# Four-direction selective scan blocks, then channel attention and feed-forward layers, on images

A Trainium2 kernel in Tile, and a series of changes to it. Each change is traced through the code, then its result is given.

For each of layers 0 and 1 and each image pair, the kernel runs a convolution, four directional scans in blocks of 1024 columns and a gated tail, passing data between them through DRAM tiles. The main loop walks over scan tiles, and each iteration writes PE, VectorE, ScalarE and GpSimd work for neighbouring tiles. Convolutions, tails and weight loads are generators that `advance()` steps in between, with `holds` true while such a generator may have a `psM` tile open. The attention and feed-forward layers follow as threads that `run` interleaves by estimated times. The four engines in `MANUAL` keep the written order, while Tile assigns slots by tag and adds the semaphores between engines and DMAs.

## The inputs

The reference program's inputs, by name, type and shape:

~~~text
x: float32 [4, 64, 64, 96]
L0_conv_in_proj_w: float32 [384, 96]
L0_conv_conv_w: float32 [192, 1, 3, 3]
L0_conv_conv_b: float32 [192]
L0_conv_x_proj_w: float32 [4, 38, 192]
L0_conv_dt_w: float32 [4, 192, 6]
L0_conv_dt_b: float32 [4, 192]
L0_conv_A_logs: float32 [768, 16]
L0_conv_Ds: float32 [768]
L0_conv_ln_w: float32 [192]
L0_conv_ln_b: float32 [192]
L0_conv_out_proj_w: float32 [96, 192]
L1_conv_in_proj_w: float32 [384, 96]
L1_conv_conv_w: float32 [192, 1, 3, 3]
L1_conv_conv_b: float32 [192]
L1_conv_x_proj_weight: float32 [4, 38, 192]
L1_conv_dt_projs_weight: float32 [4, 192, 6]
L1_conv_dt_projs_bias: float32 [4, 192]
L1_conv_A_logs: float32 [768, 16]
L1_conv_Ds: float32 [768]
L1_conv_ln_gamma: float32 [192]
L1_conv_ln_beta: float32 [192]
L1_conv_out_proj_w: float32 [96, 192]
L2_attn_Wqkv: float32 [96, 288]
L2_attn_bqkv: float32 [288]
L2_attn_Wff: float32 [96, 96]
L2_attn_bff: float32 [96]
L2_ffn_W1: float32 [384, 96]
L2_ffn_b1: float32 [384]
L2_ffn_W2: float32 [96, 384]
L2_ffn_b2: float32 [96]
L3_attn_Wqkv: float32 [96, 288]
L3_attn_bqkv: float32 [288]
L3_attn_Wff: float32 [96, 96]
L3_attn_bff: float32 [96]
L3_ffn_W1: float32 [384, 96]
L3_ffn_b1: float32 [384]
L3_ffn_W2: float32 [96, 384]
L3_ffn_b2: float32 [96]
~~~

## The kernel

This version passes the check below. Parts that the changes do not touch are left out, as marked.

~~~python
from contextlib import ExitStack
import concourse.bass as bass
import concourse.tile as tile
from concourse import mybir
from concourse.masks import make_identity
from concourse._compat import with_exitstack
F32 = mybir.dt.float32
F16 = mybir.dt.float16
BF16 = mybir.dt.bfloat16
F8 = mybir.dt.float8e5
AF = mybir.ActivationFunctionType
ALU = mybir.AluOpType
C = 96
D = 192
N = 16
R = 6
K = 4
HW = 64
L = HW * HW
T = 512
NT = L // T
TB = 1024
NTB = L // TB
J = 3
NG = 2
GN = N // NG
MANUAL = {mybir.EngineType.PE, mybir.EngineType.DVE, mybir.EngineType.Activation, mybir.EngineType.Pool}
POOL_N = (1, 4, 7, 10, 13)
@with_exitstack
def kernel_body(ctx: ExitStack, tc: tile.TileContext, ins, out, layers=(0, 1, 2, 3)):
    nc = tc.nc
    NB = out.shape[0]
    wp = ctx.enter_context(tc.tile_pool(name="wp", bufs=1))
    sp = ctx.enter_context(tc.tile_pool(name="sp", bufs=1))
    ps = ctx.enter_context(tc.tile_pool(name="ps", bufs=1, space=bass.MemoryType.PSUM))
    dr = ctx.enter_context(tc.tile_pool(name="dr", bufs=1, space=bass.MemoryType.DRAM))
    def st(shape, dtype, tag, bufs, name=None):
        return sp.tile(shape, dtype, tag=tag, name=name or tag, bufs=bufs)
    def psB():
        return ps.tile([128, TB], F32, tag="psB", name="psB", bufs=2)
    def psY():
        return ps.tile([128, TB], F32, tag="psY", name="psY", bufs=1)
    def psM(shape):
        return ps.tile(shape, F32, tag="psM", name="psM", bufs=2)
    def rep(shape, name):
        return st(shape, F32, "rep", 11, name)
    def flow(shape, name, dtype=F32):
        return st(shape, dtype, "flow", 6, name)
    def part(shape, name):
        return st(shape, F32, "part", 4, name)
    def wide(shape, name):
        return st(shape, F32, "wide", 4, name)
    def thin(shape, name):
        return st(shape, F32, "thin", 3, name)
    def small(shape, name, dtype=F32):
        return st(shape, dtype, name, 2, name)
    ident = wp.tile([128, 128], F32, tag="ident", name="ident")
    make_identity(nc, ident)
    mhalf = wp.tile([128, 32], F32, tag="mhalf", name="mhalf")
    nc.vector.memset(mhalf, -0.5)
    fourth = wp.tile([128, 8], F32, tag="fourth", name="fourth")
    nc.vector.memset(fourth, 0.25)
    gmat = wp.tile([C, C], F32, tag="gmat", name="gmat")
    nc.sync.dma_start(gmat, ins["c_gmat"])
    hmask = wp.tile([C, C], F32, tag="hmask", name="hmask")
    nc.sync.dma_start(hmask, ins["c_hmask"])
    m32 = thin([128, 32], "m32")
    nc.vector.tensor_add(m32, ident[:, 0:32], ident[:, 32:64])
    nc.vector.tensor_add(m32, m32, ident[:, 64:96])
    nc.vector.tensor_add(m32, m32, ident[:, 96:128])
    sel = wp.tile([96, N, 128], BF16, tag="sel", name="sel")
    for i in range(2):
        for h in range(2):
            nc.vector.tensor_copy(
# ... lines 75 to 77 left out
    ident8 = wp.tile([128, 128], F8, tag="ident8", name="ident8")
    nc.vector.tensor_copy(ident8, ident, saturate=False)
    fold = wp.tile([128, 64], F32, tag="fold", name="fold")
    nc.vector.tensor_add(fold, ident[:, 0:64], ident[:, 64:128])
    minus = wp.tile([96, 2 * N], BF16, tag="minus", name="minus")
    nc.vector.tensor_scalar_mul(minus, m32[0:96], -1.0)
    def per_channel(name, cols, src, tag):
        t = wp.tile([128, J, cols], F32, tag=tag, name=tag)
        for i in range(2):
            nc.sync.dma_start(t[64 * i : 64 * i + 64], src.rearrange("(j c) k -> c j k", c=64))
        return t
    def scan_weights(li):
        p = f"L{li}_"
        a = wp.tile([128, K, J, N // 2], F32, tag=p + "a", name=p + "a")
# ... lines 92 to 96 left out
                        ins[p + "alog"][k].rearrange("(j c) (q h) -> h j c q", c=64, h=2)[h, j],
                    )
        nc.scalar.activation(a, a, AF.Exp)
        nc.vector.tensor_scalar_mul(a, a, -1.0)
        return {"a": a, "dtb": per_channel("dtb", K, ins[p + "dtb"], p + "dtb"),
                "ds": per_channel("ds", K, ins[p + "ds"], p + "ds")}
    W = {}
    def conv_weights(li):
        p = f"L{li}_"
        w = {"cb": per_channel("cb", 1, ins[p + "cb"], p + "cb")}
        wf = w["wf"] = st([C, 9, D], F32, "wf", 1)
        nc.sync.dma_start(wf, ins[p + "cw"].partition_broadcast(C))
        wx = st([C, D], F32, "wx", 1)
        nc.sync.dma_start(wx, ins[p + "win"][:, 0:D])
        wz = w["wz"] = st([C, D], F32, "wz", 1)
        nc.sync.dma_start(wz, ins[p + "win"][:, D:])
        w["join"] = lambda: nc.vector.tensor_mul(wf, wf, wx.unsqueeze(1).broadcast_to([C, 9, D]))
        return w
    def skips(li):
        dsum = small([128, J, 1], "dsum")
        nc.vector.reduce_sum(dsum, W[li]["ds"], axis=mybir.AxisListType.X)
        dg = W[li]["dg"] = st([128, J, 128], F32, "dg", 1)
        for j in range(J):
            nc.scalar.activation(dg[:, j, :], ident, AF.Copy, scale=dsum[:, j, :])
    def tail_weights(li):
        p = f"L{li}_"
        lnw, lnb = (per_channel(n, 1, ins[p + n], p + n) for n in ("lnw", "lnb"))
        ow = st([128, J, C], F32, "w1", 1, "ow")
        for i in range(2):
            nc.sync.dma_start(ow[64 * i : 64 * i + 64], ins[p + "ow"].rearrange("(j c) o -> c j o", c=64))
        return {"ow": ow, "lnw": lnw, "lnb": lnb}
    def mlp_weights():
        at = [li for li in layers if li >= 2]
        n = max(len(at), 1)
        w1 = st([C, n, 4 * C], F8, "wz", 1, "w1q")
        b1f = st([128, n, 3], F32, "b1f", 1)
        held = st([128, n * (6 * C + 1) + n * 3 * C // 4], F32, "wf", 1, "pj")
        pj = held[:, 0 : n * (6 * C + 1)].rearrange("p (n c) -> p n c", n=n)
        w2 = held[:, n * (6 * C + 1) :].bitcast(F8).rearrange("p (n m c) -> p n m c", n=n, m=3)
        def quantized(q, src, shape):
            t = wide(shape, "wq")
            nc.sync.dma_start(t, src)
            yield False
            yield False
            nc.vector.tensor_copy(q, t, saturate=False)
# ... lines 142 to 152 left out
            nc.vector.tensor_copy(b1f[:, a], b1)
            b2 = small([128, C], "b2q", F8)
            yield from quantized(b2, ins[p + "b2"].partition_broadcast(128), [128, C])
            nc.vector.tensor_copy(pj[:, a, 5 * C + 1 :], b2)
            W[li] = {"pj": pj[0 : C + 1, a], "w1": w1[:, a], "w2": w2[:, a], "b1f": b1f[:, a],
                     "b2f": pj[:, a, 5 * C + 1 :]}
    MORE = 2
    eps = wp.tile([128, 1], F32, tag="eps", name="eps")
    nc.vector.memset(eps, 1e-5)
    def conv_pieces(w, xin, xc, zg, done):
        norms = []
        def part_of(n):
            xb = wide([C, T], "xb")
            nc.sync.dma_start(xb, xin[n // NT][:, n % NT * T : (n % NT + 1) * T])
            return xb
        xbs = [part_of(n) for n in range(3)]
        yield False
        yield False
        for i in range(2):
            stats = small([C, NT, 6], "gst")
            for t in range(NT):
                if t:
                    yield False
                nc.vector.bn_stats(stats[:, t, :], xbs.pop(0))
                if i * NT + t + 3 < 2 * NT:
                    xbs.append(part_of(i * NT + t + 3))
            mv = small([C, 2], "gmv")
            nc.vector.bn_aggr(mv, stats)
            yield False
            pm = psM([C, 1])
            nc.tensor.matmul(pm, gmat, mv[:, 0:1], start=True, stop=True)
            yield True
            mean = small([C, 1], "gmean")
            nc.vector.tensor_copy(mean, pm)
            dev = small([C, 1], "gdev")
            nc.vector.tensor_sub(dev, mv[:, 0:1], mean)
            nc.vector.tensor_mul(dev, dev, dev)
            nc.vector.tensor_add(dev, dev, mv[:, 1:2])
            yield False
            pv = psM([C, 1])
            nc.tensor.matmul(pv, gmat, dev, start=True, stop=True)
            yield True
            t = small([C, 1], "grs")
            nc.vector.tensor_scalar_add(t, pv, 1e-5)
            scale = small([C, 1], f"gscale{i}")
            nc.gpsimd.tensor_tensor(scale, t, mhalf[0:C, 0:1], ALU.pow)
            yield False
            shift = small([C, 1], f"gshift{i}")
            nc.vector.scalar_tensor_tensor(shift, mean, -1.0, scale, ALU.mult, ALU.mult)
            norms.append((scale, shift))
        if "join" in w:
            w.pop("join")()
        rows = T // HW
        def load(t):
            pads = []
            for i in range(2):
                r0, r1 = t * rows - 1, (t + 1) * rows + 1
                lo, hi = max(r0, 0), min(r1, HW)
                pad = wide([C, rows + 2, HW + 2], "pad")
                nc.vector.memset(pad[:, :, 0:1], 0.0)
                nc.vector.memset(pad[:, :, HW + 1 : HW + 2], 0.0)
                if lo > r0:
                    nc.vector.memset(pad[:, 0, 1 : HW + 1], 0.0)
                if hi < r1:
                    nc.vector.memset(pad[:, rows + 1, 1 : HW + 1], 0.0)
                inner = pad[:, lo - r0 : hi - r0, 1 : HW + 1]
                nc.sync.dma_start(inner, xin[i][:, lo * HW : hi * HW].rearrange("p (r c) -> p r c", c=HW))
                pads.append((pad, inner))
            return pads
        done.append(now[0])
        coming = load(0)
        for t in range(NT):
            pads, coming = coming, None
            yield False
            for i in range(2):
                nc.scalar.activation(pads[i][1], pads[i][1], AF.Identity, bias=norms[i][1], scale=norms[i][0])
            yield False
            for j in range(J):
                px = psM([128, T])
                for tap in range(9):
                    for i in range(2):
                        nc.tensor.matmul(
# ... lines 235 to 237 left out
                        )
                    yield MORE if tap < 8 else True
                xo = thin([128, T], "xo")
                nc.scalar.activation(xo, px, AF.Silu, bias=w["cb"][:, j, :])
                pz = psM([128, T])
                for i in range(2):
                    nc.tensor.matmul(
                        pz[64 * i : 64 * i + 64], w["wz"][:, 64 * j : 64 * j + 64],
                        pads[i][0][:, 1 : 1 + rows, 1 : 1 + HW], start=True, stop=True,
                    )
                zo = thin([128, T], "zo")
                nc.scalar.activation(zo, pz, AF.Silu)
                nc.sync.dma_start(xc[:, j, t * T : (t + 1) * T], xo)
                nc.sync.dma_start(zg[:, j, t * T : (t + 1) * T], zo)
                if j == J - 1 and t + 1 < NT:
                    coming = load(t + 1)
                if j == J - 1:
                    done[0] += 1
                yield False
    def tail_pieces(w, units, y, zg, xin, xout, tokens):
        U = 256
        def load(t):
            tt = slice(t * U, (t + 1) * U)
            yu, zu = (wide([128, J, U], n) for n in ("yu", "zu"))
            nc.sync.dma_start(yu, y[:, :, tt])
            nc.sync.dma_start(zu, zg[:, :, tt])
            return yu, zu
        coming = None
        for t in units:
# ... lines 267 to 313 left out
            def normalize(q):
                for i in range(2):
                    c = 2 * q + i
                    nc.scalar.activation(
                        yn[:, q, :, i, :], yt[:, q, i], AF.Identity, bias=nb[:, c : c + 1], scale=rstd[:, c : c + 1]
                    )
            def back(q):
                pn = psM([128, J, 128])
                for j in range(J):
                    nc.tensor.transpose(pn[:, j, :], yn[:, q, j].rearrange("p i c -> p (i c)"), ident)
                return pn
            def scaled(pn):
                for j in range(J):
                    nc.scalar.activation(
                        pn[:, j, :], pn[:, j, :], AF.Identity, bias=w["lnb"][:, j, :], scale=w["lnw"][:, j, :]
                    )
            def gate(q, pn):
                g = zu[:, :, q * 128 : (q + 1) * 128]
                nc.vector.tensor_mul(g, pn, g)
# ... lines 333 to 335 left out
            normalize(1)
            yield True
            scaled(pn0)
            pn1 = back(1)
            yield True
            scaled(pn1)
            yield True
            gate(0, pn0)
            n = units.index(t) + 1
            if n < len(units) and units[n] * U < flushed(y):
                coming = load(units[n])
            yield True
            gate(1, pn1)
            yield True
            if tokens:
                xo = thin([128, 2, 2, C], "xn")
                pos = []
                for i in range(2):
                    half = slice(64 * i, 64 * i + 64)
                    pos.append(psM([128, 2, 128]))
                    for q in range(2):
                        tok = slice(q * 128, (q + 1) * 128)
                        o = pos[i][:, q, 0:C]
                        nc.tensor.matmul(o, xr[:, i, tok], ident[0:C, 0:C], start=True, stop=False)
                        for j in range(J):
                            nc.tensor.matmul(o, zu[half, j, tok], w["ow"][half, j, :], start=False, stop=(j == J - 1))
                    yield True
                for i in range(2):
                    nc.scalar.copy(xo[:, i], pos[i][:, :, 0:C])
                    nc.sync.dma_start(xout[i][tt].rearrange("(q p) c -> p q c", p=128), xo[:, i])
                ready[0] = t + 1
            else:
                xo = thin([C, 2, U], "xn")
                pos = []
                for i in range(2):
                    half = slice(64 * i, 64 * i + 64)
                    pos.append(psM([C, U]))
                    nc.tensor.matmul(pos[i], ident[0:C, 0:C], xr[:, i, :], start=True, stop=False)
                    for j in range(J):
                        nc.tensor.matmul(pos[i], w["ow"][half, j, :], zu[half, j, :], start=False, stop=(j == J - 1))
                    yield True
                for i in range(2):
                    nc.scalar.copy(xo[:, i, :], pos[i])
                    nc.sync.dma_start(xout[i][:, tt], xo[:, i, :])
            yield False
    def pieces(li, k, t):
        if li == 0:
            if k in (0, 2):
                tt = t if k == 0 else NTB - 1 - t
                img = lambda v: v[:, tt * TB : (tt + 1) * TB]
                view = lambda v: v if k == 0 else v[:, ::-1]
# ... lines 387 to 389 left out
            cols = TB // HW
            tt = t if k == 1 else NTB - 1 - t
            img = lambda v: v.rearrange("p (h w) -> p h w", w=HW)[:, :, tt * cols : (tt + 1) * cols]
            def view(v):
                v = v.rearrange("p h w -> p w h")
                return v if k == 1 else v[:, ::-1, ::-1]
# ... lines 396 to 403 left out
        def by_row(r):
            return (
                lambda v: v.rearrange("p (a i b j) -> p i a b j", i=s, j=s, b=HW // s)[:, r],
                lambda o: o.rearrange("p (a b i j) -> p i a b j", i=s, j=s, b=HW // s)[:, r],
            )
        def by_band(a):
            return (
                lambda v: v.rearrange("p (a i b j) -> p a b i j", i=s, j=s, b=HW // s)[:, a],
                lambda o: o.rearrange("p (a b i j) -> p a b i j", i=s, j=s, b=HW // s)[:, a],
            )
        def resumed(py, v):
            v = v.rearrange("p (a i b j) -> p a b i j", i=s, j=s, b=HW // s)
            return [(py[:, a * TB // n : (a + 1) * TB // n], v[:, a]) for a in range(n)]
        return img, [by_row(r) for r in range(s)] if s < n else [by_band(a) for a in range(n)], resumed
    def imaged(li, k, v):
        return v.rearrange("p (h w) -> p h w", h=HW) if li == 0 and k in (1, 3) else v
    def prepare(ph, k, t):
# ... lines 421 to 427 left out
        def weights():
            if li not in W:
                W[li] = scan_weights(li)
            if t == 0 and k == 0 and "dg" not in W[li]:
                skips(li)
            if t == 0:
                xp = st([128, J, 76], F32, "xp", 1)
                nc.sync.dma_start(xp, ins[f"L{li}_xp"][k])
                dtw = st([76, J, 128], F32, "dtw", 1)
                nc.sync.dma_start(dtw[64:76], ins[f"L{li}_dtw"][k])
                order[0] = (xp, dtw)
        def load(j):
            if k == 0:
                xs.append(st([128, TB], F32, "xs", 3))
                nc.sync.dma_start(xs[j], img(xcd[ph][:, j, :]))
                return
            r = imaged(li, k, st([128, TB], F32, "delta", 3, "xraw"))
            nc.sync.dma_start(r, img(xcd[ph][:, j, :]))
            raws.append(r)
        def permute(j):
            xs.append(st([128, TB], F32, "xs", 3))
            for src, dst in views:
                nc.scalar.copy(dst(xs[j]), src(raws[j]))
        def project(s, j):
            if j == 0:
                pps.append(psM([76, T]))
            nc.tensor.matmul(
                pps[s], order[0][0][:, j, :], xs[j][:, halves[s]], start=(j == 0), stop=(j == J - 1)
            )
        def rows(s):
            if s == 0:
                p["parts"] = st([96, TB], BF16, "spB", 2)
                p["bc"] = dr.tile([4 * N, TB], F32, tag="bc", name="bc", bufs=2)
            rests.append(thin([76, T], "proj"))
            nc.scalar.copy(rests[s], pps[s])
            nc.sync.dma_start(p["bc"][:, halves[s]], rests[s][0 : 4 * N])
        def cut(s, q):
            of = taken.pop(s) if q else pps[s][0 : 2 * N]
            nc.scalar.copy(p["parts"][32 * q : 32 * q + 32, halves[s]], of)
        def take(s, q):
            of = taken[s] = psM([2 * N, T])
            part = slice(0, 32 * q + 32)
            nc.tensor.matmul(of, ident[0 : 2 * N, 0 : 2 * N], rests[s][0 : 2 * N], start=True, stop=False)
            nc.tensor.matmul(of, minus[part], p["parts"][part, halves[s]], start=False, stop=True)
        def steps(s, j):
            pds.append(psM([128, T]))
            nc.tensor.matmul(
                pds[-1], order[0][1][64:76, j, :], rests[s][64:76], start=True, stop=True
            )
        def biased(s, j):
            if s == 0:
                deltas.append(st([128, TB], F32, "delta", 3))
            nc.scalar.activation(
                deltas[j][:, halves[s]], pds[J * s + j], AF.Identity, bias=W[li]["dtb"][:, j, k : k + 1]
            )
        def softplus():
            for j in range(J):
                nc.scalar.activation(deltas[j], deltas[j], AF.Softplus)
        def inputs(j):
            nc.gpsimd.tensor_mul(xs[j], deltas[j], xs[j])
        def twice(key, j, i, h):
            if i == 0 and h == 0:
                p[key][j] = [st([128, TB], F32, "dup", 12, key[:-1]) for _ in range(2)]
            of = (deltas if key == "deltas" else xs)[j]
            nc.sync.dma_start(p[key][j][i][64 * h : 64 * h + 64], of[64 * i : 64 * i + 64])
        plan = {}
        def at(place, what, *arg):
            plan.setdefault(place, []).append((what, *arg))
# ... lines 496 to 521 left out
    def rows_of(at, g):
        first = (at * NG + g) * J * GN
        out = []
        for n in range(g * GN, (g + 1) * GN):
            for v in (0, 1):
                if v or n in POOL_N:
                    out.append((first + n - g * GN - (7 if v else 9), at, v, n))
        return sorted(out)
    def spread(task):
        _, at, v, n = task
        r = reps[at, v, n] = rep([128, TB], "crep" if v else "brep")
        row = 2 * N * v + N * (n % 2) + n - n % 2
        for h in range(2):
            nc.sync.dma_start(r[64 * h : 64 * h + 64], made[at]["bc"][row + h].partition_broadcast(64))
    def begin(i):
        at, g, j, n = tiles[i]
        f = flow([128, TB + 1], "f")
        pb = psB()
        if n in POOL_N:
            nc.gpsimd.tensor_mul(f[:, 1:], made[at]["dus"][j][n % 2], reps[at, 0, n])
        else:
            decays(i, f[:, 1:])
        scanned[i] = (pb, f)
    def row(i):
        at, g, j, n = tiles[i]
        if n not in POOL_N:
            for s in range(2):
                ss = slice(s * T, (s + 1) * T)
                nc.tensor.matmul(
                    scanned[i][0][:, ss], sel[:, n, :], made[at]["parts"][:, ss], start=True, stop=True
                )
    def decays(i, out):
        at, g, j, n = tiles[i]
        ph, k, t = blocks[at]
        nc.scalar.activation(
            out, made[at]["deltas"][j][n % 2], AF.Exp, scale=W[phases[ph][0]]["a"][:, k, j, n // 2 : n // 2 + 1]
        )
    def product(i):
        at, g, j, n = tiles[i]
        if n not in POOL_N:
            nc.vector.tensor_mul(scanned[i][0], scanned[i][0], made[at]["dus"][j][n % 2])
# ... lines 563 to 575 left out
    def weigh(i):
        at, g, j, n = tiles[i]
        f = scanned[i][1]
        nc.gpsimd.tensor_mul(f[:, 0:TB], f[:, 1:], reps[at, 1, n])
    def recall(i):
        at, g, j, n = tiles[i]
        ph, k, t = blocks[at]
        sums[at, j] = imaged(phases[ph][0], k, part([128, TB], "yold"))
        nc.sync.dma_start(sums[at, j], made[at]["img"]((yd if k else xcd)[ph][:, j, :]))
    def resume(i):
        at, g, j, n = tiles[i]
        ph, k, t = blocks[at]
        py = sums[at, g, j] = psY()
        old = sums.pop((at, j))
        of = W[phases[ph][0]]["dg"][:, j, :] if g == 0 and k == 0 else ident
        if g == 0 and k:
            parts = made[at]["resumed"](py, old)
        else:
            parts = [(py[:, s * T : (s + 1) * T], old[:, s * T : (s + 1) * T]) for s in range(2)]
        banks = len(parts) * T // TB
        for m, (o, v) in enumerate(parts):
            nc.tensor.matmul(o, of, v, start=(m % banks == 0), stop=False)
    def gather(i):
        at, g, j, n = tiles[i]
        py = sums[at, g, j]
        two = [scanned.pop(e)[1] for e in (i - 1, i)]
        for s in range(2):
            ss = slice(s * T, (s + 1) * T)
            for e in range(2):
                nc.tensor.matmul(
                    py[64 * e : 64 * e + 64, ss], fold, two[e][:, ss],
                    start=False, stop=(n == g * GN + GN - 1),
                )
# ... lines 609 to 620 left out
    Q = TB // 128
    class Step:
        def __init__(self, engine, us, take=(), give=(), wait=(), mark=None, forks=()):
            self.engine, self.us, self.take, self.give = engine, us, take, give
            self.wait, self.mark, self.forks = wait, mark, forks
    def run(threads, pools):
        busy, marks = {}, {}
        pools = {tag: [[0.0, slot] for slot in slots] for tag, slots in pools.items()}
        state = [[0.0, order, thread, next(thread), {}] for order, thread in enumerate(threads)]
        def start(s):
            at, step = max(s[0], busy.get(s[3].engine, 0.0)), s[3]
            for m in step.wait:
                if m not in marks:
                    return None
                at = max(at, marks[m])
            for tag in step.take:
                if not pools[tag]:
                    return None
                at = max(at, min(free for free, _ in pools[tag]))
            return at
        while state:
            at, _, s = min((a, s[1], s) for s in state if (a := start(s)) is not None)
            step, got = s[3], []
            for tag in step.take:
                got.append(min(pools[tag], key=lambda slot: slot[0]))
                pools[tag].remove(got[-1])
                s[4][tag] = got[-1]
            got = [slot[1] for slot in got]
            s[0] = at + step.us + (0.4 if step.engine == "PE" else 0.15)
            if step.engine:
                busy[step.engine] = at + step.us
            for tag in step.give:
                pools[tag].append([s[0], s[4].pop(tag)[1]])
            if step.mark:
                marks[step.mark] = s[0]
            state += [[s[0], s[1] + (m + 1) / 100, f, next(f), {}] for m, f in enumerate(step.forks)]
            try:
                s[3] = s[2].send(got[0] if len(got) == 1 else got)
            except StopIteration:
                state.remove(s)
    def normed(xt, ones):
        held = yield Step("DVE", 2.0, take=("stats",))
        ts = held[:, 0 : 6 * Q].rearrange("p (q h s) -> p q h s", h=2, s=3)
        for q in range(Q):
            nc.vector.bn_stats(ts[:, q].rearrange("p h s -> p (h s)"), xt[:, q, :])
        yield Step("POOL", 3.4)
        dif, tot, dev, rs, rstd, nb = (held[:, m * Q : m * Q + Q] for m in range(6, 12))
        nc.gpsimd.tensor_sub(dif, ts[:, :, 0, 1], ts[:, :, 1, 1])
        nc.gpsimd.tensor_add(tot, ts[:, :, 0, 1], ts[:, :, 1, 1])
        nc.gpsimd.tensor_add(dev, ts[:, :, 0, 2], ts[:, :, 1, 2])
        nc.gpsimd.tensor_mul(dif, dif, dif)
        nc.gpsimd.tensor_scalar(dev, dev, 1.0 / C, 1e-5, ALU.mult, ALU.add)
        nc.gpsimd.tensor_mul(dif, dif, fourth[:, 0:Q])
        nc.gpsimd.tensor_add(rs, dev, dif)
        nc.gpsimd.tensor_tensor(rstd, rs, mhalf[:, 0:Q], ALU.pow)
        nc.gpsimd.tensor_mul(tot, tot, rstd)
        to = yield Step("ACT", 3.9, take=("tn",) if ones else ("quants",))
        tn = to if ones else to[:, 3, 0 : Q * C].rearrange("p (q c) -> p q c", c=C)
        if ones:
            nc.gpsimd.memset(tn[:, :, C : C + 1], 1.0)
        nc.scalar.activation(nb, tot, AF.Copy, scale=-0.5)
        for q in range(Q):
            nc.scalar.activation(
                tn[:, q, 0:C], xt[:, q, :], AF.Identity, bias=nb[:, q : q + 1], scale=rstd[:, q : q + 1],
                **({} if ones else {"saturate": False})
            )
        pn = yield Step("PE", 1.5 if ones else 1.0, take=("psB",), give=("stats",))
        pn = pn[0 : C + ones]
        for q in range(Q):
            nc.tensor.matmul(
                pn[:, q * 128 : (q + 1) * 128], tn[:, q, :], ident if ones else ident8, start=True, stop=True
            )
        return to, pn
    def gram(b, li, t, xt, pg):
        tn, pn = yield from normed(xt, 1)
        tT = yield Step("ACT", 1.0, take=("tT",), give=("psB",))
        nc.scalar.copy(tT, pn)
        yield Step("PE", 1.1, take=("G",), give=("tn",))
        for q in range(Q):
            nc.tensor.matmul(pg, tn[:, q, :], tn[:, q, :], start=(q == 0), stop=(q == Q - 1))
        yield Step("DVE", 0.3, give=("G",), mark=("gram", b, li, t))
        if (b, li) not in begun:
            begun.add((b, li))
            nc.vector.tensor_copy(grams[b], pg)
        else:
            nc.vector.tensor_add(grams[b], pg, grams[b])
        return tT
    def attention(b, pg):
        for li in ends:
# ... lines 710 to 712 left out
            def product(rows, lhsT, rhs):
                nc.tensor.matmul(pg[0:rows, 0:C], lhsT, rhs, start=True, stop=True)
                return pg[0:rows, 0:C]
            yield Step("PE", 0.4, take=("G",), wait=[("gram", b, li, t) for t in range(NTB)])
            p = product(C + 1, grams[b], wk)
            yield Step("ACT", 0.3)
# ... lines 719 to 733 left out
    def attended(b, li, xt, tT):
        tag, n = ("psB", Q) if b < NB - 2 else ("psM", Q // 2)
        yield Step(None, 0.0, wait=(("mm", b, li),))
        for a in range(0, Q, n):
            po = yield Step("PE", 0.18 * n, take=(tag,), give=("tT",) if a + n == Q else ())
            po = (po if n == Q else late(po)).rearrange("p (q c) -> p q c", c=128)
            for q in range(n):
                o = (a + q) * 128
                nc.tensor.matmul(po[:, q, 0:C], tT[:, o : o + 128], mixed[b], start=True, stop=True)
            yield Step("DVE", 1.0 if n == Q else 0.65, give=(tag,))
            nc.vector.tensor_add(xt[:, a : a + n, :], po[:, :, 0:C], xt[:, a : a + n, :])
    def feed_forward(key, w, xt):
        quants, pn = yield from normed(xt, 0)
        yield Step("DVE", 1.25, give=("psB",))
        tq, hq = quants[0:C, 0], quants[:, 1:]
        nc.vector.tensor_copy(tq, pn, saturate=False)
        def hidden(m):
            ph = yield Step("PE", 0.7, take=("psB",))
            for h in range(2):
                hh = slice(h * T, (h + 1) * T)
                nc.tensor.matmul(ph[:, hh], w["w1"][:, m * 128 : (m + 1) * 128], tq[:, hh], start=True, stop=True)
            h16 = yield Step("ACT", 1.0, take=("h16",), give=("psB",))
            nc.scalar.copy(h16, ph)
            yield Step("DVE", 0.6)
            nc.vector.tensor_scalar(h16, h16, w["b1f"][:, m : m + 1], 0.0, ALU.add, ALU.max)
            yield Step("DVE", 0.9, give=("h16",), mark=("hq", *key, m))
            nc.vector.tensor_copy(hq[:, m, :], h16, saturate=False)
        def outer(h):
            tag = "O" if key[0] < NB - 2 else "psM"
            pz = yield Step("PE", 1.0, take=(tag,))
            pz = (pz if tag == "O" else late(pz)).rearrange("p (q c) -> p q c", c=128)
            for q in range(4):
                a = 4 * h + q
                for m in range(3):
                    nc.tensor.matmul(
                        pz[:, q, 0:C], hq[:, m, a * 128 : (a + 1) * 128], w["w2"][:, m, :],
                        start=(m == 0), stop=(m == 2),
                    )
            o16 = yield Step("ACT", 0.5, take=("o16",), give=(tag,), mark=("o", *key, h))
            nc.scalar.copy(o16, pz[:, :, 0:C])
            yield Step("POOL", 0.95)
            nc.gpsimd.tensor_add(o16, o16, w["b2f"].unsqueeze(1).broadcast_to([128, 4, C]))
            yield Step("POOL", 0.95, give=("o16",), mark=("x", *key, h))
            xb = xt[:, 4 * h : 4 * h + 4, :]
            nc.gpsimd.tensor_add(xb, o16, xb)
        yield Step(None, 0.0, forks=[hidden(m) for m in range(3)])
        yield Step(None, 0.0, wait=[("hq", *key, m) for m in range(3)], forks=[outer(h) for h in range(2)])
        yield Step(None, 0.0, give=("quants",), wait=[("o", *key, h) for h in range(2)])
        yield Step(None, 0.0, wait=[("x", *key, h) for h in range(2)])
    def quarter(b, t, pg):
        fresh = [("tail", 4 * t + 3)] if b >= NB - 2 else []
        xt = yield Step(None, 4.0, take=("xt",), wait=fresh)
        nc.sync.dma_start(xt, xtd[b][t * TB : (t + 1) * TB].rearrange("(a p) c -> p a c", p=128))
        for m, li in enumerate(ends):
            if m == 0:
                tT = yield from gram(b, li, t, xt, pg)
            yield from attended(b, li, xt, tT)
            yield from feed_forward((b, li, t), W[li], xt)
            if m + 1 < len(ends):
                tT = yield from gram(b, ends[m + 1], t, xt, pg)
        yield Step(None, 3.0, give=("xt",))
        nc.sync.dma_start(out[b, t * TB : (t + 1) * TB].rearrange("(a p) c -> p a c", p=128), xt)
    def late(m, banks={}):
        if m not in banks:
            banks[m] = psM([128, T])
        return banks[m]
    ends, begun = [li for li in layers if li >= 2], set()
    grams = [st([C + 1, C + 1], F32, "gram", NB) for _ in range(NB)]
    mixed = [st([C + 1, C], F32, "mm", NB) for _ in range(NB)]
    pairs = NB // 2
    last = max(li for li in layers if li < 2)
    phases = [(li, pair) for li in (0, 1) if li in layers for pair in range(pairs)]
    xcd, zgd, yd = (
        [dr.tile([128, J, L], F32, tag=f"{n}{ph}", name=f"{n}{ph}") for ph in range(len(phases))]
        for n in ("xcd", "zgd", "yd")
    )
    xd = {(li, b): dr.tile([C, L], F32, tag=f"xd{li}{b}", name=f"xd{li}{b}") for li in (0, 1) for b in range(NB)}
    xtd = [dr.tile([L, C], F32, tag=f"xtd{b}", name=f"xtd{b}") for b in range(NB)]
    xof = {b: ins["x"][b] for b in range(NB)}
    xins = []
    for li, pair in phases:
        two = (2 * pair, 2 * pair + 1)
        xins.append([xof[b] for b in two])
        xof.update({b: xd[li, b] for b in two})
    done, ready = [[0] for _ in phases], [0]
    cw, tw = {}, {}
    def conv(ph):
        li = phases[ph][0]
        if li not in cw:
            cw[li] = conv_weights(li)
        yield from conv_pieces(cw[li], xins[ph], xcd[ph], zgd[ph], done[ph])
    def flushed(y):
        return L if y is not yd[-1] else max(0, (now[0] - 8) // per - (len(blocks) - NTB)) * TB
    def tail(ph, units=range(L // 256)):
        li, pair = phases[ph]
        if li not in tw:
            tw[li] = tail_weights(li)
        yield from tail_pieces(
            tw[li], units, yd[ph], zgd[ph], xins[ph],
            [xtd[2 * pair + i] if li == last else xd[li, 2 * pair + i] for i in range(2)], li == last
        )
    def behind(ph):
        if ph == 0:
            yield from convs[0]
        if ph + 1 < len(phases) and ph == 0:
            yield from conv(1)
        if ph > 0:
            yield from tail(ph - 1)
            if ph + 1 < len(phases):
                yield from conv(ph + 1)
        if ph + 1 == len(phases):
            yield from mlp_weights()
            yield from tail(ph, range(rest))
    blocks = [(ph, k, t) for ph in range(len(phases)) for k in range(K) for t in range(NTB)]
    tiles = [(at, g, j, n) for at in range(len(blocks)) for g in range(NG) for j in range(J)
             for n in range(g * GN, (g + 1) * GN)]
    per = NG * J * GN
    made, reps, sums, states, scanned, order = {}, {}, {}, {}, {}, [None]
    end = len(tiles)
    now, rest = [0], (L - TB) // 256
    with tc.manual_schedule(engines=MANUAL):
        convs = [conv(0)]
        while done[0][0] < TB // T:
            next(convs[0])
        made[0], plan, kept = prepare(*blocks[0])
        if len(phases) > pairs:
            W[phases[-1][0]] = scan_weights(phases[-1][0])
        for place in sorted(plan):
            for what, *arg in plan[place]:
                what(*arg)
        aside, holds, todo = None, False, {}
        def advance():
            nonlocal aside, holds
            holds = next(aside, None) if aside is not None else None
            if holds is None:
                aside = None
        def late_by(i, ph):
            if done[0][0] < NT:
                return True
            if ph + 1 == len(phases) or len(done[ph + 1]) < 2:
                return False
            start, goal = done[ph + 1][1], ((ph + 1) * K * NTB - 2) * per
            return done[ph + 1][0] * (goal - start) < NT * (i - start)
        rows = [row for at in range(len(blocks)) for g in range(NG) for row in rows_of(at, g)]
        for i in range(-9, end + 4):
            while rows and rows[0][0] <= i:
                spread(rows.pop(0))
            if 0 <= i + 7 < end and tiles[i + 7][1] == 0 and tiles[i + 7][3] == 0:
                recall(i + 7)
            if 0 <= i + 2 < end:
                begin(i + 2)
            if 0 <= i - 3 < end and tiles[i - 3][3] % GN == GN - 1:
                flush(i - 3)
            if 0 <= i - 2 < end and tiles[i - 2][3] % 2:
                gather(i - 2)
            if 0 <= i + 2 < end:
                row(i + 2)
            if 0 <= i < end:
                scan(i)
            if 0 <= i + 2 < end and tiles[i + 2][3] in POOL_N:
                decays(i + 2, scanned[i + 2][0])
            if 0 <= i + 1 < end:
                product(i + 1)
            if 0 <= i < end:
                weigh(i)
            at, place = divmod(i, per)
            now[0] = i
            if 0 <= i < end:
                if place == 4 and at % (K * NTB) == 0:
                    while aside is not None:
                        advance()
                    aside = behind(blocks[at][0])
                plan = at + 1 < len(blocks)
                if plan:
                    if place == 0:
                        made[at + 1], nexts, kept = prepare(*blocks[at + 1])
                        for later, tasks in nexts.items():
                            todo[i + later] = todo.get(i + later, []) + tasks
                    ph1, k1, t1 = blocks[at + 1]
                    if place == min(nexts):
                        need = (t1 + 1) * TB // T if k1 == 0 else NT
                        while done[ph1][0] < need:
                            advance()
                    if place == kept[0]:
                        while holds:
                            advance()
                for what, *arg in todo.pop(i, ()):
                    what(*arg)
                if aside is not None and not (plan and place in kept):
                    advance()
                    if holds == MORE and late_by(i, blocks[at][0]):
                        advance()
            if 0 <= i - 2 < end and tiles[i - 2][3] % GN == 0:
                resume(i - 2)
        now[0] = end + per
        def remaining():
            nonlocal aside
            t = 0
            while t < L // 256:
                while t < ready[0]:
                    yield Step(None, 5.0 * (t + 1 == ready[0]), mark=("tail", t))
                    t += 1
                yield Step(None, 0.9)
                if aside is None:
                    aside = tail(len(phases) - 1, range(rest, L // 256))
                advance()
        bank = psY()
        pg = bank[0 : C + 1, 0 : C + 1]
        def several(n, shape, dtype, tag, bufs, name):
            return [st(shape, dtype, tag, bufs, name) for _ in range(n)]
        spare = flow([128, TB], "spare")
        pools = {
# ... lines 946 to 949 left out
            "h16": several(2, [128, TB], F16, "spB", 2, "h16"),
            "stats": [spare[:, 96 * m : 96 * m + 96] for m in range(6)],
            "o16": [spare[:, 576 + 192 * m : 768 + 192 * m].bitcast(F16).rearrange("p (q c) -> p q c", c=C) for m in range(2)],
            "psB": [psB(), psB()], "psM": [0, 1], "G": [None], "O": [bank[:, T:]],
        }
        threads = [remaining()]
        for b in range(NB):
            threads += [quarter(b, t, pg) for t in range(NTB)] + [attention(b, pg)]
        run(threads, pools)
def lay_out(inputs):
# ... lines 960 to 1008 left out
def build(a, layers=(0, 1, 2, 3)):
# ... lines 1010 to 1013 left out
    aps = {
        k: nc.dram_tensor(f"in_{k}", v.shape, mybir.dt.from_np(v.dtype), kind="ExternalInput").ap()
        for k, v in a.items()
    }
    out = nc.dram_tensor("out_0", (a["x"].shape[0], L, C), F32, kind="ExternalOutput").ap()
# ... lines 1019 to 1021 left out
def kernel(**inputs):
    from concourse.bass_utils import run_bass_kernel_spmd as run
    a = lay_out(inputs)
    nc, arrays = build(a)
    r = run(nc, [arrays], core_ids=[0])
    return r.results[0]["out_0"].reshape(a["x"].shape[0], HW, HW, C)
~~~

## The check

Each version is built for the chip and then run in the instruction-level simulator with its race detector on. The run must end, and the outputs must be finite and agree with the reference within bounds. A version can fail by a data race (a PSUM bank conflict among them), a semaphore race, a deadlock, NaN or inf, wrong values, a read of memory that it has not written, or a refusal by the build. The simulator fills memory that was never written with NaN and refuses most reads of bytes that still belong to an earlier tile. Tile gives a tile its slot at its first write; tiles of one tag take their slots in the order in which the code first writes them, while other ready work may be reordered; a deadlock over slots is found when the kernel is built.

## Change 1, to the kernel above

~~~diff
--- before.py
+++ after.py
@@ -348,20 +348,19 @@
             gate(1, pn1)
             yield True
             if tokens:
+                po = psM([128, 2, 2, 128])
                 xo = thin([128, 2, 2, C], "xn")
-                pos = []
                 for i in range(2):
                     half = slice(64 * i, 64 * i + 64)
-                    pos.append(psM([128, 2, 128]))
                     for q in range(2):
                         tok = slice(q * 128, (q + 1) * 128)
-                        o = pos[i][:, q, 0:C]
+                        o = po[:, i, q, 0:C]
                         nc.tensor.matmul(o, xr[:, i, tok], ident[0:C, 0:C], start=True, stop=False)
                         for j in range(J):
                             nc.tensor.matmul(o, zu[half, j, tok], w["ow"][half, j, :], start=False, stop=(j == J - 1))
                     yield True
+                nc.scalar.copy(xo, po[:, :, :, 0:C])
                 for i in range(2):
-                    nc.scalar.copy(xo[:, i], pos[i][:, :, 0:C])
                     nc.sync.dma_start(xout[i][tt].rearrange("(q p) c -> p q c", p=128), xo[:, i])
                 ready[0] = t + 1
             else:
~~~

The change gathers the token branch of `tail_pieces` into one `psM` tile `po` holding both images and evacuates it with a single `nc.scalar.copy`. Two things are to be checked: whether each of the four accumulation groups in `po` is complete before the next `start=True` reaches its bank, and whether `po`, held across the `yield True` points, leaves the other `psM` users a slot in time.

`po = psM([128, 2, 2, 128])` is 512 fp32 per partition, one whole 2 KiB bank, shared by four groups of four matmuls. Each group opens with `start=True` on the `xr` matmul and ends at `j == J - 1` before the next opens. By the Trainium skill's page on PSUM a start clears the bank's written bits and leaves the data, so finished sums survive it.

`psM` has two slots and `po` takes one, so one stays for other users across the yields. That place holds.

What decides is the row tile. `half` is 0:64 for image 0 and 64:128 for image 1, so the `zu`/`ow` matmuls come first from row tile 0, then from row tile 64. Image 0 ends on columns 128:224 and image 1 continues on 256:352: other columns, same bank, all four quadrants. That page leaves it to software to keep row tiles apart in one bank. Between them stand one `xr` matmul and a `yield True`; the only reader of `po` comes after both images, so nothing tells PE that image 0's matmuls are complete. The two writes collide.

Verdict: it fails with a data race.

Result: the version failed with a data race.

~~~text
PsumBankConflict: PSUM bank conflict (core 0): PE WRITE(psM_39955) and the earlier PE WRITE(psM_39955) both use PSUM bank 0, partitions 0-31, and nothing orders them: the earlier instruction is PE instruction #15476 and engine PE is only synchronized with PE instructions through #15452. PSUM collision: two Tensor Engine matmuls from different row tiles (stationary operands at SBUF partitions 0 and 64, tiling mode 64x128) write the same PSUM bank quadrant (partitions 0-127 and 0-127) without ordering. The PE array runs different row tiles of one tiling mode concurrently; on trn2 this is NRT error 1004 (PSUM_COLLISION) at 4 or more fp32 columns per matmul and silently wrong sums at 1-2 columns. Order the two with a semaphore wait, or put them on different banks. (neuron-cc's scheduler fences such pairs, in a pass concourse does not run; Tile serializes the accesses to each PSUM bank.)
[cut]
~~~

## Change 2, to the kernel above

~~~diff
--- before.py
+++ after.py
@@ -162,7 +162,7 @@
     def conv_pieces(w, xin, xc, zg, done):
         norms = []
         def part_of(n):
-            xb = wide([C, T], "xb")
+            xb = thin([C, T], "xb")
             nc.sync.dma_start(xb, xin[n // NT][:, n % NT * T : (n % NT + 1) * T])
             return xb
         xbs = [part_of(n) for n in range(3)]
~~~

The change moves the `xb` statistics tiles of `conv_pieces` from the four-slot `wide` tag to the three-slot `thin` tag. Two things are to be checked: whether each refill by `part_of` takes a slot whose earlier reader can already finish, and whether the `proj` tiles that `rows` writes can get a `thin` slot while `xb` tiles await their `bn_stats` across yields.

`xbs = [part_of(n) for n in range(3)]` primes three tiles, and `thin` has 3 slots. Each `nc.vector.bn_stats(stats[:, t, :], xbs.pop(0))` then ends one tile, and the following `part_of` takes its slot, so the refills have their reader written ahead of them. Until 13 of the 16 parts are read, every yield leaves all three slots held.

`conv(0)` is past its statistics before the first block, but `conv(1)` runs as `aside` during phase 0, where each block's `rows` writes two `proj` tiles by `nc.scalar.copy(rests[s], pps[s])`. At the `kept` places the regular `advance()` of `aside` is skipped. The copy therefore meets three held slots, and the next `bn_stats` is written iterations later.

The `MANUAL` engines keep written order. ACT stops at the copy, with later `decays` behind it. PE's `take` and `steps` need `rests[s]`, and later `row` matmuls stand behind them. DVE's `product` needs `row`, and `bn_stats` stands behind `product`. The copy waits for a slot, the slot for `bn_stats`, and `bn_stats` for the copy.

Verdict: it deadlocks.

Result: the version deadlocked.

~~~text
DeadlockException: Deadlock detected!
Tile dtw_3531 (needed by I-3532, InstDMACopy from kernel.py::437) is waiting for a slot of tag 'dtw' (without tag= or offset=, a tile's tag is its name) of pool 'sp' (bufs=1); all of that tag's slots are held by dtw_498.
Tile xr_13752 (needed by I-13753, InstDMACopy from kernel.py::280) is waiting for a slot of tag 'xr' (without tag= or offset=, a tile's tag is its name) of pool 'sp' (bufs=1); all of that tag's slots are held by xr_13289.
Tile wf_19088 (needed by I-19089, InstDMACopy from kernel.py::108) is waiting for a slot of tag 'wf' (without tag= or offset=, a tile's tag is its name) of pool 'sp' (bufs=1); all of that tag's slots are held by wf_133.
[cut]
~~~

## Change 3, to the kernel above

~~~diff
--- before.py
+++ after.py
@@ -58,8 +58,6 @@
     make_identity(nc, ident)
     mhalf = wp.tile([128, 32], F32, tag="mhalf", name="mhalf")
     nc.vector.memset(mhalf, -0.5)
-    fourth = wp.tile([128, 8], F32, tag="fourth", name="fourth")
-    nc.vector.memset(fourth, 0.25)
     gmat = wp.tile([C, C], F32, tag="gmat", name="gmat")
     nc.sync.dma_start(gmat, ins["c_gmat"])
     hmask = wp.tile([C, C], F32, tag="hmask", name="hmask")
@@ -106,7 +104,7 @@
         w = {"cb": per_channel("cb", 1, ins[p + "cb"], p + "cb")}
         wf = w["wf"] = st([C, 9, D], F32, "wf", 1)
         nc.sync.dma_start(wf, ins[p + "cw"].partition_broadcast(C))
-        wx = st([C, D], F32, "wx", 1)
+        wx = wide([C, D], "wx")
         nc.sync.dma_start(wx, ins[p + "win"][:, 0:D])
         wz = w["wz"] = st([C, D], F32, "wz", 1)
         nc.sync.dma_start(wz, ins[p + "win"][:, D:])
@@ -162,7 +160,7 @@
     def conv_pieces(w, xin, xc, zg, done):
         norms = []
         def part_of(n):
-            xb = wide([C, T], "xb")
+            xb = thin([C, T], "xb")
             nc.sync.dma_start(xb, xin[n // NT][:, n % NT * T : (n % NT + 1) * T])
             return xb
         xbs = [part_of(n) for n in range(3)]
@@ -219,7 +217,6 @@
                 nc.sync.dma_start(inner, xin[i][:, lo * HW : hi * HW].rearrange("p (r c) -> p r c", c=HW))
                 pads.append((pad, inner))
             return pads
-        done.append(now[0])
         coming = load(0)
         for t in range(NT):
             pads, coming = coming, None
@@ -348,20 +345,19 @@
             gate(1, pn1)
             yield True
             if tokens:
+                po = psM([128, 2, 2, 128])
                 xo = thin([128, 2, 2, C], "xn")
-                pos = []
                 for i in range(2):
                     half = slice(64 * i, 64 * i + 64)
-                    pos.append(psM([128, 2, 128]))
                     for q in range(2):
                         tok = slice(q * 128, (q + 1) * 128)
-                        o = pos[i][:, q, 0:C]
+                        o = po[:, i, q, 0:C]
                         nc.tensor.matmul(o, xr[:, i, tok], ident[0:C, 0:C], start=True, stop=False)
                         for j in range(J):
                             nc.tensor.matmul(o, zu[half, j, tok], w["ow"][half, j, :], start=False, stop=(j == J - 1))
                     yield True
+                nc.scalar.copy(xo, po[:, :, :, 0:C])
                 for i in range(2):
-                    nc.scalar.copy(xo[:, i], pos[i][:, :, 0:C])
                     nc.sync.dma_start(xout[i][tt].rearrange("(q p) c -> p q c", p=128), xo[:, i])
                 ready[0] = t + 1
             else:
@@ -659,19 +655,18 @@
             except StopIteration:
                 state.remove(s)
     def normed(xt, ones):
-        held = yield Step("DVE", 2.0, take=("stats",))
+        held = yield Step("DVE", 3.1, take=("stats",))
         ts = held[:, 0 : 6 * Q].rearrange("p (q h s) -> p q h s", h=2, s=3)
         for q in range(Q):
             nc.vector.bn_stats(ts[:, q].rearrange("p h s -> p (h s)"), xt[:, q, :])
-        yield Step("POOL", 3.4)
         dif, tot, dev, rs, rstd, nb = (held[:, m * Q : m * Q + Q] for m in range(6, 12))
-        nc.gpsimd.tensor_sub(dif, ts[:, :, 0, 1], ts[:, :, 1, 1])
-        nc.gpsimd.tensor_add(tot, ts[:, :, 0, 1], ts[:, :, 1, 1])
-        nc.gpsimd.tensor_add(dev, ts[:, :, 0, 2], ts[:, :, 1, 2])
-        nc.gpsimd.tensor_mul(dif, dif, dif)
-        nc.gpsimd.tensor_scalar(dev, dev, 1.0 / C, 1e-5, ALU.mult, ALU.add)
-        nc.gpsimd.tensor_mul(dif, dif, fourth[:, 0:Q])
-        nc.gpsimd.tensor_add(rs, dev, dif)
+        nc.vector.tensor_sub(dif, ts[:, :, 0, 1], ts[:, :, 1, 1])
+        nc.vector.tensor_add(tot, ts[:, :, 0, 1], ts[:, :, 1, 1])
+        nc.vector.tensor_add(dev, ts[:, :, 0, 2], ts[:, :, 1, 2])
+        nc.vector.scalar_tensor_tensor(dif, dif, C / 4, dif, ALU.mult, ALU.mult)
+        nc.vector.tensor_add(dev, dev, dif)
+        nc.vector.tensor_scalar(rs, dev, 1.0 / C, 1e-5, ALU.mult, ALU.add)
+        yield Step("POOL", 1.9)
         nc.gpsimd.tensor_tensor(rstd, rs, mhalf[:, 0:Q], ALU.pow)
         nc.gpsimd.tensor_mul(tot, tot, rstd)
         to = yield Step("ACT", 3.9, take=("tn",) if ones else ("quants",))
@@ -773,9 +768,9 @@
             nc.scalar.copy(o16, pz[:, :, 0:C])
             yield Step("POOL", 0.95)
             nc.gpsimd.tensor_add(o16, o16, w["b2f"].unsqueeze(1).broadcast_to([128, 4, C]))
-            yield Step("POOL", 0.95, give=("o16",), mark=("x", *key, h))
+            yield Step("DVE", 0.65, give=("o16",), mark=("x", *key, h))
             xb = xt[:, 4 * h : 4 * h + 4, :]
-            nc.gpsimd.tensor_add(xb, o16, xb)
+            nc.vector.tensor_add(xb, o16, xb)
         yield Step(None, 0.0, forks=[hidden(m) for m in range(3)])
         yield Step(None, 0.0, wait=[("hq", *key, m) for m in range(3)], forks=[outer(h) for h in range(2)])
         yield Step(None, 0.0, give=("quants",), wait=[("o", *key, h) for h in range(2)])
@@ -867,13 +862,6 @@
             holds = next(aside, None) if aside is not None else None
             if holds is None:
                 aside = None
-        def late_by(i, ph):
-            if done[0][0] < NT:
-                return True
-            if ph + 1 == len(phases) or len(done[ph + 1]) < 2:
-                return False
-            start, goal = done[ph + 1][1], ((ph + 1) * K * NTB - 2) * per
-            return done[ph + 1][0] * (goal - start) < NT * (i - start)
         rows = [row for at in range(len(blocks)) for g in range(NG) for row in rows_of(at, g)]
         for i in range(-9, end + 4):
             while rows and rows[0][0] <= i:
@@ -921,7 +909,7 @@
                     what(*arg)
                 if aside is not None and not (plan and place in kept):
                     advance()
-                    if holds == MORE and late_by(i, blocks[at][0]):
+                    if holds == MORE and (i % 2 == 0 or done[0][0] < NT):
                         advance()
             if 0 <= i - 2 < end and tiles[i - 2][3] % GN == 0:
                 resume(i - 2)
~~~

The change retags `xb` and `wx`, merges the token outputs into `po`, moves `normed` arithmetic and a residual add to VectorE, and replaces `late_by` with an even-`i` rule. Two things are to be checked: whether `proj` and `xb` tiles can share the three `thin` slots without a circular wait, and whether each block's `xcd` input is written before `prepare`'s loads under the new pacing.

Three calls of `part_of` fill the three `thin` slots, and each `bn_stats` is followed by a refill until 13 of 16 parts are read. So up to then, between two advances of `conv(1)`, which runs beside the phase 0 blocks, all three slots belong to `xb` tiles whose `bn_stats` is not yet written. In that state `rows` writes `nc.scalar.copy(rests[s], pps[s])` into a fourth `thin` tile, and `kept` places skip the regular `advance()`. ACT blocks at the copy, PE blocks at `take` and `steps` that read `rests[s]`, later `row` matmuls queue behind, and DVE's `product` waits for them with `bn_stats` behind it. No slot can come free: a circle.

The pacing is harmless: `while done[ph1][0] < need: advance()` still precedes the first task of the next block, so the `xcd` stores are written before its loads.

A second fault lies in `po`, where row tiles 0 and 64 write one bank with no wait between them. That would show only when the program runs; the slot circle stops the build before it.

Verdict: it deadlocks.

Result: the version deadlocked.

~~~text
DeadlockException: Deadlock detected!
Tile dtw_3529 (needed by I-3530, InstDMACopy from kernel.py::433) is waiting for a slot of tag 'dtw' (without tag= or offset=, a tile's tag is its name) of pool 'sp' (bufs=1); all of that tag's slots are held by dtw_496.
Tile xr_13750 (needed by I-13751, InstDMACopy from kernel.py::277) is waiting for a slot of tag 'xr' (without tag= or offset=, a tile's tag is its name) of pool 'sp' (bufs=1); all of that tag's slots are held by xr_13287.
Tile wf_19086 (needed by I-19087, InstDMACopy from kernel.py::106) is waiting for a slot of tag 'wf' (without tag= or offset=, a tile's tag is its name) of pool 'sp' (bufs=1); all of that tag's slots are held by wf_131.
[cut]
~~~

## Change 4, to the kernel above

~~~diff
--- before.py
+++ after.py
@@ -219,7 +219,6 @@
                 nc.sync.dma_start(inner, xin[i][:, lo * HW : hi * HW].rearrange("p (r c) -> p r c", c=HW))
                 pads.append((pad, inner))
             return pads
-        done.append(now[0])
         coming = load(0)
         for t in range(NT):
             pads, coming = coming, None
@@ -867,13 +866,6 @@
             holds = next(aside, None) if aside is not None else None
             if holds is None:
                 aside = None
-        def late_by(i, ph):
-            if done[0][0] < NT:
-                return True
-            if ph + 1 == len(phases) or len(done[ph + 1]) < 2:
-                return False
-            start, goal = done[ph + 1][1], ((ph + 1) * K * NTB - 2) * per
-            return done[ph + 1][0] * (goal - start) < NT * (i - start)
         rows = [row for at in range(len(blocks)) for g in range(NG) for row in rows_of(at, g)]
         for i in range(-9, end + 4):
             while rows and rows[0][0] <= i:
@@ -921,7 +913,7 @@
                     what(*arg)
                 if aside is not None and not (plan and place in kept):
                     advance()
-                    if holds == MORE and late_by(i, blocks[at][0]):
+                    if holds == MORE and (i % 2 == 0 or done[0][0] < NT):
                         advance()
             if 0 <= i - 2 < end and tiles[i - 2][3] % GN == 0:
                 resume(i - 2)
~~~

The change removes `late_by` and the start index appended to `done`, and allows a second `advance()` after `MORE` on even `i` or while the first convolution is unfinished. Two things are to be checked: whether `done[ph1][0]` reaches `need` before the next block's `xcd` loads are written, and whether no `psM` tile of `aside` stays open when the `kept` places begin.

`done[0] += 1` stands after the stores of `xo` and `zo` for the last `j`, so it counts finished 512-column pieces. At `place == min(nexts)`, the first place of the next block's tasks, `while done[ph1][0] < need: advance()` runs before `todo` is served, with `need` 2, 4, 6, 8 for `k1 == 0` and 8 otherwise. Whatever the pace was, the stores into `xcd` are written before the loads, and Tile orders accesses to one DRAM tile. Entry 1 of `done` has lost its reader together with its writer.

In the printed lines only the tap loop of `conv_pieces` yields `MORE`, so the even-`i` rule speeds no tail or weight step shown there. A second `advance()` goes to the next tap's `MORE` or, at tap 8, to `True`, still on the same `px`. `holds` keeps the newest value. At `kept[0]`, `while holds: advance()` passes every 2 and `True` and ends on the `False` written after ACT has read `px` and `pz`. The `need` loop also stops on a `False`, since `done` rises just before one. During `kept` places `aside` therefore holds neither `psM` slot.

Verdict: it passes the check.

Result: the version passed the check.

## Change 5, on top of change 4

~~~diff
--- before.py
+++ after.py
@@ -662,15 +662,14 @@
         ts = held[:, 0 : 6 * Q].rearrange("p (q h s) -> p q h s", h=2, s=3)
         for q in range(Q):
             nc.vector.bn_stats(ts[:, q].rearrange("p h s -> p (h s)"), xt[:, q, :])
-        yield Step("POOL", 3.4)
         dif, tot, dev, rs, rstd, nb = (held[:, m * Q : m * Q + Q] for m in range(6, 12))
-        nc.gpsimd.tensor_sub(dif, ts[:, :, 0, 1], ts[:, :, 1, 1])
-        nc.gpsimd.tensor_add(tot, ts[:, :, 0, 1], ts[:, :, 1, 1])
-        nc.gpsimd.tensor_add(dev, ts[:, :, 0, 2], ts[:, :, 1, 2])
-        nc.gpsimd.tensor_mul(dif, dif, dif)
-        nc.gpsimd.tensor_scalar(dev, dev, 1.0 / C, 1e-5, ALU.mult, ALU.add)
-        nc.gpsimd.tensor_mul(dif, dif, fourth[:, 0:Q])
-        nc.gpsimd.tensor_add(rs, dev, dif)
+        nc.vector.tensor_sub(dif, ts[:, :, 0, 1], ts[:, :, 1, 1])
+        nc.vector.tensor_add(tot, ts[:, :, 0, 1], ts[:, :, 1, 1])
+        nc.vector.tensor_add(dev, ts[:, :, 0, 2], ts[:, :, 1, 2])
+        nc.vector.scalar_tensor_tensor(dif, dif, C / 4, dif, ALU.mult, ALU.mult)
+        nc.vector.tensor_add(dev, dev, dif)
+        nc.vector.tensor_scalar(rs, dev, 1.0 / C, 1e-5, ALU.mult, ALU.add)
+        yield Step("POOL", 1.9)
         nc.gpsimd.tensor_tensor(rstd, rs, mhalf[:, 0:Q], ALU.pow)
         nc.gpsimd.tensor_mul(tot, tot, rstd)
         to = yield Step("ACT", 3.9, take=("tn",) if ones else ("quants",))
@@ -772,9 +771,9 @@
             nc.scalar.copy(o16, pz[:, :, 0:C])
             yield Step("POOL", 0.95)
             nc.gpsimd.tensor_add(o16, o16, w["b2f"].unsqueeze(1).broadcast_to([128, 4, C]))
-            yield Step("POOL", 0.95, give=("o16",), mark=("x", *key, h))
+            yield Step("DVE", 0.65, give=("o16",), mark=("x", *key, h))
             xb = xt[:, 4 * h : 4 * h + 4, :]
-            nc.gpsimd.tensor_add(xb, o16, xb)
+            nc.vector.tensor_add(xb, o16, xb)
         yield Step(None, 0.0, forks=[hidden(m) for m in range(3)])
         yield Step(None, 0.0, wait=[("hq", *key, m) for m in range(3)], forks=[outer(h) for h in range(2)])
         yield Step(None, 0.0, give=("quants",), wait=[("o", *key, h) for h in range(2)])
~~~

The change moves most of `normed`'s statistics arithmetic and the final residual add of `outer` from GpSimd to VectorE, folding the quarter factor into `C / 4`. Two things are to be checked: whether `rs` still equals the variance plus 1e-5 when GpSimd raises it to a power, and whether the add into `xt` is written before every later reader of `xt`.

`scalar_tensor_tensor(dif, dif, C / 4, dif, ALU.mult, ALU.mult)` gives 24 times the squared difference of the half means. Adding it to `dev`, the sum of the two third statistics, then multiplying by `1.0 / C` and adding 1e-5 gives `dev / C + dif * dif / 4 + 1e-5`, the same value that the four GpSimd steps it replaces gave. All outputs are eight-column slices of `held` at columns 48 to 95, clear of `ts` in 0 to 47. `rs` is written on VectorE before the `POOL` step with `pow`, and Tile puts the wait between the engines.

In `run`, a step's mark is set and its code is written by `s[2].send` in the same pass. The add into `xb` is thus written in the pass that sets `("x", *key, h)`, and `yield Step(None, 0.0, wait=[("x", *key, h) for h in range(2)])` is picked only in a later pass, for both halves. The next `gram` or the final store of `xt` follows that step. `o16` is given back in the same pass too, so its next ScalarE write comes after the add, and Tile orders each pair across engines.

Verdict: it passes the check.

Result: the version passed the check.

## Change 6, on top of change 5

~~~diff
--- before.py
+++ after.py
@@ -58,8 +58,6 @@
     make_identity(nc, ident)
     mhalf = wp.tile([128, 32], F32, tag="mhalf", name="mhalf")
     nc.vector.memset(mhalf, -0.5)
-    fourth = wp.tile([128, 8], F32, tag="fourth", name="fourth")
-    nc.vector.memset(fourth, 0.25)
     gmat = wp.tile([C, C], F32, tag="gmat", name="gmat")
     nc.sync.dma_start(gmat, ins["c_gmat"])
     hmask = wp.tile([C, C], F32, tag="hmask", name="hmask")
@@ -347,20 +345,19 @@
             gate(1, pn1)
             yield True
             if tokens:
+                po = psM([128, 2, 2, 128])
                 xo = thin([128, 2, 2, C], "xn")
-                pos = []
                 for i in range(2):
                     half = slice(64 * i, 64 * i + 64)
-                    pos.append(psM([128, 2, 128]))
                     for q in range(2):
                         tok = slice(q * 128, (q + 1) * 128)
-                        o = pos[i][:, q, 0:C]
+                        o = po[:, i, q, 0:C]
                         nc.tensor.matmul(o, xr[:, i, tok], ident[0:C, 0:C], start=True, stop=False)
                         for j in range(J):
                             nc.tensor.matmul(o, zu[half, j, tok], w["ow"][half, j, :], start=False, stop=(j == J - 1))
                     yield True
+                nc.scalar.copy(xo, po[:, :, :, 0:C])
                 for i in range(2):
-                    nc.scalar.copy(xo[:, i], pos[i][:, :, 0:C])
                     nc.sync.dma_start(xout[i][tt].rearrange("(q p) c -> p q c", p=128), xo[:, i])
                 ready[0] = t + 1
             else:
@@ -658,7 +655,7 @@
             except StopIteration:
                 state.remove(s)
     def normed(xt, ones):
-        held = yield Step("DVE", 2.0, take=("stats",))
+        held = yield Step("DVE", 3.1, take=("stats",))
         ts = held[:, 0 : 6 * Q].rearrange("p (q h s) -> p q h s", h=2, s=3)
         for q in range(Q):
             nc.vector.bn_stats(ts[:, q].rearrange("p h s -> p (h s)"), xt[:, q, :])
~~~

The change deletes the `fourth` constant, merges the token outputs of `tail_pieces` into one `psM` tile `po`, and charges `normed`'s first step 3.1. Two things are to be checked: whether the order that `run` now emits keeps every pooled slot's readers ahead of its next writer, and whether the accumulation groups sharing `po`'s bank keep their sums until the single copy reads them.

In `run`, a taken slot leaves `pools[tag]` and returns at `give`, in the same pass that writes the step's code, so its next taker is written in a later pass. `stats` returns at the PE step of `normed`, after the ACT step has written the reads of `nb` and `rstd`. The 3.1 changes only which thread goes next and which free slot it takes, and `fourth` has no reader in the version it starts from. This place holds.

`po` fills one 2 KiB bank with four groups, each closed before the next `start=True`, which clears bits and not data. The groups differ in their operands, though. Image 0 reads `zu` and `ow` on partitions 0:64, image 1 on 64:128: two row tiles of the PE array, both writing all 128 partitions of that bank. The Trainium skill's PSUM page says that different row tiles may not access one bank together and that software must separate them. From the last `zu` matmul of image 0 to the first of image 1 there is an `xr` matmul, a `yield True` and no reader of `po`. No wait on PE's own completion arises, and the two writes race.

Verdict: it fails with a data race.

Result: the version failed with a data race.

~~~text
PsumBankConflict: PSUM bank conflict (core 0): PE WRITE(psM_39953) and the earlier PE WRITE(psM_39953) both use PSUM bank 0, partitions 0-31, and nothing orders them: the earlier instruction is PE instruction #15476 and engine PE is only synchronized with PE instructions through #15452. PSUM collision: two Tensor Engine matmuls from different row tiles (stationary operands at SBUF partitions 0 and 64, tiling mode 64x128) write the same PSUM bank quadrant (partitions 0-127 and 0-127) without ordering. The PE array runs different row tiles of one tiling mode concurrently; on trn2 this is NRT error 1004 (PSUM_COLLISION) at 4 or more fp32 columns per matmul and silently wrong sums at 1-2 columns. Order the two with a semaphore wait, or put them on different banks. (neuron-cc's scheduler fences such pairs, in a pass concourse does not run; Tile serializes the accesses to each PSUM bank.)
[cut]
~~~

## Change 7, to the kernel above

~~~diff
--- before.py
+++ after.py
@@ -219,7 +219,6 @@
                 nc.sync.dma_start(inner, xin[i][:, lo * HW : hi * HW].rearrange("p (r c) -> p r c", c=HW))
                 pads.append((pad, inner))
             return pads
-        done.append(now[0])
         coming = load(0)
         for t in range(NT):
             pads, coming = coming, None
~~~

The change deletes `done.append(now[0])` from `conv_pieces`, so `done` keeps only its progress counter while `late_by` stays as written. Two things are to be checked: whether `late_by` only indexes `done[ph + 1][1]` when that entry exists, and whether the loops that force `advance()` still write all needed `xcd` columns before `prepare`'s loads, without closing a cycle over slots.

`done` starts as `[[0] for _ in phases]`, and the deleted line was what lengthened an entry. Each entry now has length 1. Once `done[0][0]` is 8, `late_by` meets `ph + 1 == len(phases) or len(done[ph + 1]) < 2` and returns False, so `done[ph + 1][1]` is never indexed. The second `advance()` remains for the first convolution alone.

A later convolution has 26 yields of statistics and 32 for each of 8 pieces, and it advances once per iteration outside `kept`. If it is late, `while done[ph1][0] < need: advance()` writes the missing pieces at `min(nexts)`, before any task of the next block, so the `xcd` stores precede the loads.

Forced steps close no circle. `px` is read by ACT in the step after its last tap and `pz` in the step that writes it, and `xo` and `zo` by stores written in that same step. The pads of piece `t` have all readers written before `load(t + 1)`, so two pairs fit the four `wide` slots, as do three `xb` tiles. At `kept[0]`, `while holds: advance()` still closes `aside`'s `psM` tile.

Verdict: it passes the check.

Result: the version passed the check.

## Change 8, on top of change 5

~~~diff
--- before.py
+++ after.py
@@ -106,7 +106,7 @@
         w = {"cb": per_channel("cb", 1, ins[p + "cb"], p + "cb")}
         wf = w["wf"] = st([C, 9, D], F32, "wf", 1)
         nc.sync.dma_start(wf, ins[p + "cw"].partition_broadcast(C))
-        wx = st([C, D], F32, "wx", 1)
+        wx = wide([C, D], "wx")
         nc.sync.dma_start(wx, ins[p + "win"][:, 0:D])
         wz = w["wz"] = st([C, D], F32, "wz", 1)
         nc.sync.dma_start(wz, ins[p + "win"][:, D:])
@@ -162,7 +162,7 @@
     def conv_pieces(w, xin, xc, zg, done):
         norms = []
         def part_of(n):
-            xb = wide([C, T], "xb")
+            xb = thin([C, T], "xb")
             nc.sync.dma_start(xb, xin[n // NT][:, n % NT * T : (n % NT + 1) * T])
             return xb
         xbs = [part_of(n) for n in range(3)]
@@ -347,20 +347,19 @@
             gate(1, pn1)
             yield True
             if tokens:
+                po = psM([128, 2, 2, 128])
                 xo = thin([128, 2, 2, C], "xn")
-                pos = []
                 for i in range(2):
                     half = slice(64 * i, 64 * i + 64)
-                    pos.append(psM([128, 2, 128]))
                     for q in range(2):
                         tok = slice(q * 128, (q + 1) * 128)
-                        o = pos[i][:, q, 0:C]
+                        o = po[:, i, q, 0:C]
                         nc.tensor.matmul(o, xr[:, i, tok], ident[0:C, 0:C], start=True, stop=False)
                         for j in range(J):
                             nc.tensor.matmul(o, zu[half, j, tok], w["ow"][half, j, :], start=False, stop=(j == J - 1))
                     yield True
+                nc.scalar.copy(xo, po[:, :, :, 0:C])
                 for i in range(2):
-                    nc.scalar.copy(xo[:, i], pos[i][:, :, 0:C])
                     nc.sync.dma_start(xout[i][tt].rearrange("(q p) c -> p q c", p=128), xo[:, i])
                 ready[0] = t + 1
             else:
@@ -658,7 +657,7 @@
             except StopIteration:
                 state.remove(s)
     def normed(xt, ones):
-        held = yield Step("DVE", 2.0, take=("stats",))
+        held = yield Step("DVE", 3.1, take=("stats",))
         ts = held[:, 0 : 6 * Q].rearrange("p (q h s) -> p q h s", h=2, s=3)
         for q in range(Q):
             nc.vector.bn_stats(ts[:, q].rearrange("p h s -> p (h s)"), xt[:, q, :])
~~~

The change puts `wx` under `wide` and `xb` under `thin`, merges the token outputs into one `psM` tile `po`, and charges `normed`'s first step 3.1. Two things are to be checked: whether `wx` keeps its `wide` slot until `join` has read it without blocking another tile, and whether `proj` tiles can obtain `thin` slots while `xb` tiles await `bn_stats`.

`wx = wide([C, D], "wx")` holds one of four `wide` slots until `w.pop("join")()` reads it after the statistics. In between `conv_pieces` writes no other `wide` tile: `xb` is now `thin`, the pads are loaded after `join`, and a tail in the same generator has ended first. That place holds.

`thin` has 3 slots, and `part_of` is called three times before the first yield and again after each `bn_stats` for 13 of 16 parts. While `conv(1)` is suspended before its 14th `bn_stats`, beside the phase 0 blocks, all three slots wait for a `bn_stats` not yet written. There `rows` writes `nc.scalar.copy(rests[s], pps[s])` into a new `thin` tile, and `kept` places skip the convolution's regular step. ACT stands at that copy; PE stands at `take` and `steps`, which read `rests[s]`, with later `row` matmuls behind; DVE's `product` needs `row`, with `bn_stats` behind. Each waits for the next, and no slot returns.

`po` adds a fault: row tiles 0 and 64 write one PSUM bank unordered. It needs a running program, and the slot circle already stops the build.

Verdict: it deadlocks.

Result: the version deadlocked.

~~~text
DeadlockException: Deadlock detected!
Tile dtw_3531 (needed by I-3532, InstDMACopy from kernel.py::435) is waiting for a slot of tag 'dtw' (without tag= or offset=, a tile's tag is its name) of pool 'sp' (bufs=1); all of that tag's slots are held by dtw_498.
Tile xr_13752 (needed by I-13753, InstDMACopy from kernel.py::279) is waiting for a slot of tag 'xr' (without tag= or offset=, a tile's tag is its name) of pool 'sp' (bufs=1); all of that tag's slots are held by xr_13289.
Tile wf_19088 (needed by I-19089, InstDMACopy from kernel.py::108) is waiting for a slot of tag 'wf' (without tag= or offset=, a tile's tag is its name) of pool 'sp' (bufs=1); all of that tag's slots are held by wf_133.
[cut]
~~~
